# Gated cross-attention, then two-expert token routing and expert feed-forward layers

A Trainium2 kernel in raw Bass, and a series of changes to it. Each change is traced through the code, then its result is given.

The kernel handles eight batches of 512 tokens: it projects queries, keys and values, computes attention in 52 steps per batch, and routes every token to two experts whose rows are scattered to `routed`. Each engine has its own program, and hand-placed semaphores are the only ordering between engines. PSUM is split into six `scores` banks, one `acc` bank that accumulates weighted values, and one `spare` bank that serves the small side jobs in `FILL_AT`. The last batch has its own `last` function on each engine, which reuses the `scores` banks for transposes and output projections in two halves of two tiles. The second phase, `experts`, walks blocks of 128 routed rows and reuses `scores` as `ps_hidden` and `ps_y` and `spare` as `ps_rows`.

## The inputs

The reference program's inputs, by name, type and shape:

~~~text
x: float32 [8, 512, 256]
ctx_1024: float32 [8, 1601, 256]
g_xattn: float32 [1]
g_ffn: float32 [1]
L0_xattn_Wq: float32 [256, 256]
L0_xattn_Wk: float32 [256, 256]
L0_xattn_Wv: float32 [256, 256]
L0_xattn_Wo: float32 [256, 256]
L0_ffn_router_w: float32 [8, 256]
L0_ffn_w1: float32 [8, 256, 1024]
L0_ffn_w2: float32 [8, 1024, 256]
~~~

## The kernel

This version passes the check below. Parts that the changes do not touch are left out, as marked.

~~~python
from contextlib import ExitStack
import numpy as np
import concourse.bass as bass
from concourse import mybir
ALU = mybir.AluOpType
ACT = mybir.ActivationFunctionType
AX = mybir.AxisListType
F32 = mybir.dt.float32
BF16 = mybir.dt.bfloat16
I32 = mybir.dt.int32
U32 = mybir.dt.uint32
SP_ENGINE = mybir.EngineType.SP
DVE_ENGINE = mybir.EngineType.DVE
P = 128
B, N, D = 8, 512, 256
L = 1601
H = 16
DH = D // H
E, HID = 8, 1024
EPS = 1e-5
PLAN_STEPS = 17
KC = D // P
NT = N // P
LT = (L + P - 1) // P
GH = 4
G = H // GH
STEPS = G * LT
UNITS = 2 * STEPS
RING = 4
SLOTS = 3
K_PART = (0, 0, 0, 1, 1, 1, 2, 2)
Q_PART = (0, 1, 2, 0, 1, 2, 0, 1)
BLOCKS = len(K_PART)
KCHUNK = 4
KCOLS = [(L * i) // KCHUNK for i in range(KCHUNK + 1)]
KCMAX = max(KCOLS[i + 1] - KCOLS[i] for i in range(KCHUNK))
CHUNKS = KC + KC * KCHUNK
VF = (LT + 1) // 2
TOKENS = B * N
ROW = D + 2
BLK = 128
PAD_ROWS = N + BLK
REGION = TOKENS + BLK
SPARE = E * REGION
NBLK = (2 * TOKENS) // BLK + E - 1
HC = HID // P
LOADS = 16 * 2 * BLOCKS
FILL_AT = {
    1: ("next", "k", 0), 3: ("next", "k", 1), 4: ("tail", "o_turn", 3), 5: ("tail", "attn_turn", 1),
    7: ("tail", "out_proj", 0), 9: ("tail", "out_proj", 1), 11: ("next", "k", 2), 13: ("next", "k", 3),
    15: ("next", "k", 4), 16: ("cur", "o_turn", 0), 18: ("next", "k", 5), 19: ("tail", "row_turn", 0),
    20: ("tail", "row_turn", 1), 22: ("tail", "logits", 0), 24: ("next", "k", 6), 26: ("next", "k", 7),
    27: ("next", "x_turn", 0), 28: ("next", "x_turn", 1), 29: ("cur", "o_turn", 1), 31: ("next", "q", 0),
    33: ("next", "q", 1), 35: ("next", "v", 0), 37: ("next", "v", 1), 38: ("tail", "prefix", 0),
    40: ("next", "v", 2), 42: ("next", "v", 3), 44: ("next", "v", 4), 46: ("next", "v", 5),
    47: ("next", "v", 6), 48: ("cur", "attn_turn", 0), 49: ("cur", "o_turn", 2),
}
LAST_BATCH_FILL_AT = {**FILL_AT, 44: ("tail", "pads", 0)}
HALVED = ("k", "q", "v", "own_v", "out_proj")
LAST_V = (("v", VF - 1), ("own_v", VF - 1))
FIRST_BATCH_FILL_AT = {
    1: ("cur", "own_v", 3), 3: ("cur", "own_v", 4), 5: ("cur", "own_v", 5), 6: ("cur", "own_v", 6),
    11: ("next", "k", 0), 13: ("next", "k", 1), 15: ("next", "k", 2), 16: ("cur", "o_turn", 0),
    18: ("next", "k", 3), 20: ("next", "k", 4), 22: ("next", "k", 5), 24: ("next", "k", 6), 26: ("next", "k", 7),
    27: ("next", "x_turn", 0), 28: ("next", "x_turn", 1), 29: ("cur", "o_turn", 1), 31: ("next", "q", 0),
    33: ("next", "q", 1), 35: ("next", "v", 0), 37: ("next", "v", 1), 39: ("next", "v", 2), 41: ("next", "v", 3),
    42: ("cur", "o_turn", 2), 44: ("next", "v", 4), 46: ("next", "v", 5), 47: ("next", "v", 6),
    48: ("cur", "attn_turn", 0),
}
EARLY = (("k", 0), ("k", 1), ("x_turn", 0), ("x_turn", 1), ("k", 2), ("q", 0), ("k", 3), ("k", 4), ("k", 5), ("k", 6),
         ("k", 7), ("q", 1), ("v", 0), ("v", 1), ("v", 2))
EARLY_SPLIT = [piece for piece in EARLY if piece[0] in ("k", "q")]
EARLY_COPIED = [piece for piece in EARLY if piece[0] not in ("k", "q")]
BANKS_EARLY = 8
WARM_TURNS = 24
ORDER = [KC + i for i in range(KC * KCHUNK)] + list(range(KC))
LOGITS = 22
ROUTE = 25
PLACE = 39
OUT = 9
STATS_X = (7, 11, 12, 13)
CENTRE_X = 17
class Iteration:
    def __init__(self, b, tail=True, cur=True, nxt=True):
        self.b, self.tail, self.cur, self.next = b, tail, cur, nxt
        has = {"tail": tail, "cur": cur, "next": nxt}
        self.ahead = nxt and not (b + 2 >= B)
        self.table = FIRST_BATCH_FILL_AT if b == 0 else LAST_BATCH_FILL_AT if b == B - 1 else FILL_AT
        order = [self.table[s] for s in sorted(self.table) if has[self.table[s][0]]]
        self.number = {(name, i): n for n, (_, name, i) in enumerate(order)}
        self.fills = len(order)
        full = len(FILL_AT)
        ahead = sum(1 for kind, _, _ in FILL_AT.values() if kind == "next")
        self.base = 0 if b == 0 else len(FIRST_BATCH_FILL_AT) + (b - 1) * full
    def fill(self, s):
        if s not in self.table:
            return None
        kind, name, i = self.table[s]
        return (name, i) if {"tail": self.tail, "cur": self.cur, "next": self.next}[kind] else None
    def halves(self, s):
        now, after = self.fill(s), self.fill(s + 1)
        begun = after and after[0] in HALVED and after not in LAST_V
        assert not (begun and now) or now[0] in HALVED
        if now:
            split = now[0] in HALVED and now not in LAST_V
            return [(now, (1,) if split else (0, 1))]
        return [(after, (0,))] if begun else []
    def chunk(self, name, i):
        c = i if name == "q" else KC + i
        return c, ORDER.index(c), columns(name, i)
    def made(self, name, i):
        return self.base + self.number[(name, i)] + 1
def columns(name, i):
    return N if name == "q" else KCOLS[i % KCHUNK + 1] - KCOLS[i % KCHUNK]
def over_batches(eng, run):
    run(Iteration(0, tail=False))
    for b in range(1, B - 1):
        run(Iteration(b))
    run(Iteration(B - 1, nxt=False))
def wait(eng, sem, value):
    if not (isinstance(value, int) and value <= 0):
        eng.wait_ge(sem, value)
def wait_apart(eng, sem, value, passed):
    eng.wait_ge(sem, value)
    eng.sem_inc(passed, 1)
class Chain:
    def __init__(self, eng, sem, before):
        self.eng, self.sem, self.n, self.any = eng, sem, before, False
    def __call__(self, ins):
        self.n, self.any = self.n + 1, True
        ins.then_inc(self.sem, 1)
    def settle(self):
        if self.any:
            self.eng.wait_ge(self.sem, self.n)
def in_turn(chain, steps):
    chain.settle()
    next(steps, None)
def rows_of(lt):
    return min(P, L - lt * P)
def attention_and_routing(nc, ctx, block, keep, x, ctx_t, g_xattn, g_ffn, wq_t, wk_t, wv_t, wo_t, router_t,
                          w1, w2, out, routed, q_parts_dram, k_parts_dram):
    ident, tri, ones, pad_row, plan = (keep[name] for name in ("ident", "tri", "ones", "pad_row", "plan"))
    w1_all, w2_all, pads_in, expert_in = (keep[name] for name in ("w1_all", "w2_all", "pads_in", "expert_in"))
    x_rows = x.rearrange("b (t p) c -> b p t c", p=P)
    out_rows = out[0:TOKENS, :].rearrange("(b t p) c -> b p t c", p=P, t=NT)
    ctx_rows = ctx_t.rearrange("b (k p) l -> b p k l", p=P)
    def sb(name, shape, dt=F32):
        return ctx.enter_context(nc.sbuf_tensor(name, shape, dt))
    def sem(name):
        return ctx.enter_context(nc.semaphore(name))
# ... lines 151 to 215 left out
    EARLY_PART = 3 * N // 2
    half_tiles = [range(2 * half, 2 * half + 2) for half in range(2)]
    half_cols = [slice(half * N // 2, (half + 1) * N // 2) for half in range(2)]
    scores = ctx.enter_context(nc.psum_tensor("scores", [P, 2 * SLOTS, N], F32))
    acc = ctx.enter_context(nc.psum_tensor("acc", [P, N], F32))
    spare = ctx.enter_context(nc.psum_tensor("spare", [P, N], F32))
    def early_bank(n):
        return (*(scores[:, i, :] for i in range(2 * SLOTS)), spare[:, :], acc[:, :])[n % BANKS_EARLY]
    wq_in, wk_in, wv_in, wo_in = (sem(f"{w}_in") for w in ("wq", "wk", "wv", "wo"))
    gates_in = sem("gates_in")
# ... lines 226 to 264 left out
    place_step = sem("place_step")
    rows_out = sem("rows_out")
    x2_stored = sem("x2_stored")
    centred1 = sem("centred1")
# ... lines 269 to 287 left out
    pads_known = sem("pads_known")
    keep.update(room=room, projections=projections, q_stack=q_stack, parts=parts, row_t=row_t, scores=scores, spare=spare,
                plan_step=plan_step, rows_out=rows_out, x2_stored=x2_stored, last_placed=last_placed)
    passed_sp, passed_dve, passed_pool = (sem(f"passed_{e}") for e in ("sp", "dve", "pool"))
    ROUTE_STEPS, PLACE_STEPS = 25, 6
    DVE_SETUP = 6 + 2 * E
    def load_w1(eng, e):
        eng.dma_start(w1_all[:, e * KC * HID:(e + 1) * KC * HID].rearrange("p (k h) -> p k h", k=KC),
                      w1[e].rearrange("(k p) h -> p k h", p=P)).then_inc(expert_in[e], 16)
    def load_q_block(eng, arrived, b, g, blk):
        eng.dma_start(q_stack[slice(blk, P, BLOCKS), g, :, :],
                      q_parts_dram[b % 2, Q_PART[blk], g * GH * DH:(g + 1) * GH * DH, :].rearrange(
                          "(h c) n -> c h n", c=DH)).then_inc(arrived, 16)
    def load_k_block(eng, arrived, b, g, blk, cols=slice(0, L)):
        eng.dma_start(k_stack[slice(blk, P, BLOCKS), g, :, cols],
                      k_parts_dram[b % 2, K_PART[blk], g * GH * DH:(g + 1) * GH * DH, cols].rearrange(
                          "(h c) n -> c h n", c=DH)).then_inc(arrived, 16)
    def stacks_by(b, g):
        return b * LOADS - (LOADS if b > 0 and g == 0 else 0)
    HALFWAY = KCOLS[KCHUNK // 2]
# ... lines 308 to 317 left out
    def stored_early(eng, *pieces):
        for piece in pieces:
            eng.wait_ge(early_stored[EARLY_SPLIT.index(piece)], 16)
# ... lines 321 to 333 left out
        def load_stacks(b, g):
            for blk in range(BLOCKS):
                load_q_block(sp, stack_in[g], b, g, blk)
                load_k_block(sp, stack_in[g], b, g, blk)
        def load_x(it):
            sp.wait_ge(fill_taken, it.made("x_turn", 1))
            sp.dma_start(x_in[:, :, :], x_rows[it.b + 2]).then_inc(x_loaded, 16)
        def load_ctx(it):
            sp.wait_ge(fill_taken, it.made("v", VF - 1))
            sp.dma_start(ctx_sb[:, :, :], ctx_rows[it.b + 2]).then_inc(ctx_loaded, 16)
        def first():
            sp.dma_start(x_in[:, :, :], x_rows[0]).then_inc(x_loaded, 16)
            for c in range(KCHUNK):
                cols = slice(KCOLS[c], KCOLS[c + 1])
                sp.dma_start(ctx_sb[:, :, cols], ctx_rows[0][:, :, cols]).then_inc(early_ctx[c], 16)
            for w_sb, w, w_in in ((wv_sb, wv_t, wv_in), (wo_sb, wo_t, wo_in), (router_sb, router_t, wo_in)):
                sp.dma_start(w_sb[:, :, :], w.rearrange("(k p) n -> p k n", p=P)).then_inc(w_in, 16)
            for i in range(3):
                store_early(sp, "k", i)
            stored_early(sp, ("k", 0), ("k", 1))
            for blk in range(BLOCKS):
                load_k_block(sp, early_k_in[0], 0, 0, blk, slice(0, HALFWAY))
            store_early(sp, "k", 3)
            stored_early(sp, ("k", 2), ("k", 3))
            for blk in range(BLOCKS):
                load_k_block(sp, early_k_in[1], 0, 0, blk, slice(HALFWAY, L))
            stored_early(sp, ("q", 0))
            load_stacks(0, 1)
            sp.wait_ge(early_copied, KC)
            sp.dma_start(x_in[:, :, :], x_rows[1]).then_inc(x_loaded, 16)
# ... lines 364 to 405 left out
        def load_w1_behind(group):
            for e in range(E):
                if min(G, -(-(e + 1) * KC * HID // (GH * L // 2))) == group:
                    load_w1(sp, e)
# ... lines 410 to 417 left out
        def last():
            b = B - 1
            for group in range(1, G + 1):
                sp.wait_ge(scores_ready, b * UNITS + group * 2 * LT)
                load_w1_behind(group)
                if group == G - 1:
                    write_pads()
            sp.wait_ge(vz_ready, B * STEPS)
            sp.wait_ge(pv_done, B * STEPS)
            for e in range(E):
                sp.dma_start(w2_all[:, e * HC * D:(e + 1) * HC * D].rearrange("p (k c) -> p k c", k=HC),
                             w2[e].rearrange("(k p) c -> p k c", p=P)).then_inc(expert_in[e], 16)
            sp.wait_ge(last_x2_ready, NT)
            sp.dma_start(out_rows[b], x2[:, :, :]).then_inc(x2_stored, 16)
        first()
        over_batches(sp, run)
        last()
        sp.wait_ge(x2_stored, B * 16)
    @block.tensor
    def _(pe):
        def turn_x(bank, i):
            for t in range(NT):
                mm = pe.transpose(bank[:, t * P:(t + 1) * P], x_in[:, t, i * P:(i + 1) * P], ident[:, :])
            return mm
        def project_q(bank, i, halves):
            for k in halves:
                mm = pe.matmul(bank[:, :], wq_sb[:, k, i * P:(i + 1) * P], x_t[:, k, :], start=(k == 0), stop=(k == KC - 1))
            return mm
        def project_k(bank, i, halves):
            m, c = i // KCHUNK, i % KCHUNK
            for k in halves:
                mm = pe.matmul(bank[:, 0:KCOLS[c + 1] - KCOLS[c]], wk_sb[:, k, m * P:(m + 1) * P],
                               ctx_sb[:, k, KCOLS[c]:KCOLS[c + 1]], start=(k == 0), stop=(k == KC - 1))
            return mm
        def project_v(bank, i, halves):
            for lt in (2 * i + h for h in halves if 2 * i + h < LT):
                r = rows_of(lt)
                for k in range(KC):
                    mm = pe.matmul(bank[0:r, (lt % 2) * D:(lt % 2 + 1) * D], ctx_sb[:, k, lt * P:lt * P + r],
                                   wv_sb[:, k, :], start=(k == 0), stop=(k == KC - 1))
            return mm
        def first():
            pe.wait_ge(constants, 1)
            for _ in range(WARM_TURNS):
                pe.transpose(acc[:, 0:P], ones[:, :], ident[:, :])
            for n, (name, i) in enumerate(EARLY):
                if n >= BANKS_EARLY:
                    before = EARLY[n - BANKS_EARLY]
                    if before in EARLY_SPLIT:
                        pe.wait_ge(early_split, EARLY_SPLIT.index(before) + 1)
                    else:
                        pe.wait_ge(early_copied, EARLY_COPIED.index(before) + 1)
                if (name, i) == ("k", 0):
                    pe.wait_ge(wk_in, 16)
                if name == "k" and i < KCHUNK:
                    pe.wait_ge(early_ctx[i], 16)
                if (name, i) == ("x_turn", 0):
                    pe.wait_ge(constants, 1)
                    pe.wait_ge(xn_ready, 2)
                if (name, i) == ("q", 0):
                    pe.wait_ge(wq_in, 16)
                    pe.wait_ge(early_copied, KC)
                if (name, i) == ("v", 0):
                    pe.wait_ge(wv_in, 16)
                bank = early_bank(n)
                if name == "k":
                    mm = project_k(bank, i, (0, 1))
                elif name == "q":
                    mm = project_q(bank, i, (0, 1))
                elif name == "v":
                    mm = project_v(bank, i, (0, 1))
                else:
                    mm = turn_x(bank, i)
                mm.then_inc(early_ready, 1)
        def fill(it, name, i, halves):
            b = it.b
            if 0 not in halves:
# ... lines 495 to 510 left out
            elif name == "o_turn":
                pe.wait_ge(acc_taken, b * G + i + 1 if i < G - 1 else b * G)
                for t in range(NT):
                    mm = pe.transpose(spare[:, t * P:(t + 1) * P], o_acc[:, t * P:(t + 1) * P], ident[:, :])
            elif name == "attn_turn":
                for t in range(NT):
                    mm = pe.transpose(spare[:, t * P:(t + 1) * P], attn[:, t, i * P:(i + 1) * P], ident[:, :])
            elif name == "out_proj":
                if i == 0:
# ... lines 520 to 524 left out
            elif name == "row_turn":
                pe.wait_ge(rows_ready, 2 * b)
                for t in range(NT):
                    mm = pe.transpose(spare[:, t * P:(t + 1) * P], routed_rows[:, 0, t, i * P:(i + 1) * P], ident[:, :])
            elif name == "logits":
                for t in range(NT // 2, NT):
# ... lines 531 to 533 left out
            elif name == "pads":
                mm = pe.matmul(spare[:, 0:E], ones[:, :], seen[:, :], start=True, stop=True)
            else:
                pe.wait_ge(route_step, b * ROUTE_STEPS)
                pe.matmul(spare[:, 0:NT * E], tri[:, :], chosen[:, :, :], start=True, stop=False)
                mm = pe.matmul(spare[:, 0:NT * E], ones[:, :], seen_at[:, :, :], start=False, stop=True)
            if 1 in halves:
                mm.then_inc(fill_ready, 1)
# ... lines 542 to 547 left out
        def unit_scores(b, s, p):
# ... lines 549 to 564 left out
            for j in (2 * p, 2 * p + 1):
                r = rows_of(lt)
                mm = pe.matmul(scores[0:r, 2 * (u % SLOTS) + j % 2, :], k_stack[:, g, j, lt * P:lt * P + r],
                               q_stack[:, g, j, :], start=True, stop=True)
            mm.then_inc(scores_ready, 1)
        def weigh(b, s):
# ... lines 571 to 575 left out
            for j in range(GH):
                mm = pe.matmul(acc[32 * j:32 * j + 32, :], vz[0:r, s % RING, j, :], probs[0:r, s % RING, j, :],
                               start=(lt == 0), stop=(lt == LT - 1))
            mm.then_inc(pv_done, 1)
# ... lines 580 to 590 left out
                    weigh(it.b, s - 2)
                if s < 2 and it.tail:
                    weigh(it.b - 1, STEPS + s - 2)
        def last():
            b = B - 1
            fills = Iteration(b, nxt=False)
            def project(t, k):
                return pe.matmul(scores[:, 2 + (t + 2) % NT, 0:D], attn_t[:, k, t * P:(t + 1) * P], wo_sb[:, k, :],
                                 start=(k == 0), stop=(k == KC - 1))
            weigh(b, STEPS - 2)
            pe.wait_ge(fill_taken, fills.base + fills.fills)
            pe.wait_ge(exp_done, B * UNITS - 2)
            for t in half_tiles[0]:
                project(t, 0)
            weigh(b, STEPS - 1)
            pe.wait_ge(exp_done, B * UNITS)
            for t in half_tiles[1]:
                project(t, 0)
            for half in range(2):
                pe.wait_ge(acc_taken, B * G + half)
                for t in half_tiles[half]:
                    mm = pe.transpose(scores[:, half, t * P:(t + 1) * P], o_acc[:, t * P:(t + 1) * P], ident[:, :])
                mm.then_inc(last_o_turned, 1)
            for half in range(2):
                pe.wait_ge(last_attn_ready, half + 1)
                for t in half_tiles[half]:
                    mm = pe.transpose(scores[:, half, t * P:(t + 1) * P], attn[:, t, P:2 * P], ident[:, :])
                mm.then_inc(last_attn_turned, 1)
            for half in range(2):
                pe.wait_ge(last_attn_copied, half + 1)
                for t in half_tiles[half]:
                    project(t, 1).then_inc(last_projected, 1)
            for half in range(2):
                pe.wait_ge(rows_ready, 2 * b + half + 1)
                for k in range(KC):
                    for t in half_tiles[half]:
                        mm = pe.transpose(scores[:, 2 * half + k, t * P:(t + 1) * P], routed_rows[:, 0, t, k * P:(k + 1) * P], ident[:, :])
                    mm.then_inc(last_rows_turned, 1)
                pe.wait_ge(last_row_t_by_act, 2 + half)
                if half == 1:
                    pe.wait_ge(last_row_t_by_dve, 1)
                for t in half_tiles[half]:
                    for k in range(KC):
                        mm = pe.matmul(spare[:, t * E:(t + 1) * E], row_t[:, k, t * P:(t + 1) * P],
                                       router_sb[:, k, :], start=(k == 0), stop=(k == KC - 1))
            mm.then_inc(last_logits_ready, 1)
            pe.wait_ge(last_chosen, 1)
            pe.matmul(spare[:, 0:NT * E], tri[:, :], chosen[:, :, :], start=True, stop=False)
            pe.matmul(spare[:, 0:NT * E], ones[:, :], seen[:, :].unsqueeze(1).to_broadcast([P, NT, E]), start=False, stop=False)
            for t in range(NT - 1):
                mm = pe.matmul(spare[:, (t + 1) * E:NT * E], ones[:, :],
                               chosen[:, t, :].unsqueeze(1).to_broadcast([P, NT - 1 - t, E]), start=False, stop=(t == NT - 2))
            mm.then_inc(last_prefixed, 1)
            pe.matmul(acc[:, 0:E], ones[:, :], seen[:, :], start=True, stop=False)
            for t in range(NT):
                mm = pe.matmul(acc[:, 0:E], ones[:, :], chosen[:, t, :], start=False, stop=(t == NT - 1))
            mm.then_inc(counted, 1)
        first()
        over_batches(pe, run)
        last()
    @block.scalar
    def _(act):
        def first():
            act.dma_start(wk_sb[:, :, :], wk_t.rearrange("(k p) n -> p k n", p=P)).then_inc(wk_in, 16)
            act.dma_start(wq_sb[:, :, :], wq_t.rearrange("(k p) n -> p k n", p=P)).then_inc(wq_in, 16)
            for g_sb, g_in in ((gx, g_xattn), (gf, g_ffn)):
                act.dma_start(g_sb[:, :], g_in.partition_broadcast(P)).then_inc(gates_in, 16)
            act.wait_ge(dve_setup, DVE_SETUP)
            act.wait_ge(gates_in, 32)
            act.activation(tgx[:, :], gx[:, :], ACT.Tanh).then_inc(tanh_ready, 1)
            act.activation(tgf[:, :], gf[:, :], ACT.Tanh).then_inc(tanh_ready, 1)
            for n, (name, i) in enumerate(EARLY):
                act.wait_ge(early_ready, n + 1)
                bank = early_bank(n)
                if name in ("q", "k"):
                    cols = columns(name, i)
                    act.activation(early_parts[:, EARLY_SPLIT.index((name, i)), 0, 0:cols], bank[:, 0:cols], ACT.Copy,
                                   scale=D ** -0.5 if name == "q" else 1.0).then_inc(high_ready, 1)
                elif name == "x_turn":
                    act.copy(x_t[:, i, :], bank[:, :]).then_inc(early_copied, 1)
                else:
                    act.copy(v_ones[:, 0, 2 * i:2 * i + 2, :, 0:DH],
                             bank[:, :].rearrange("p (t h c) -> p t h c", t=2, h=H)).then_inc(early_copied, 1)
        def take(it, name, i):
            b = it.b
            if name in ("q", "k"):
                c, at, n = it.chunk(name, i)
                act.wait_ge(fill_ready, it.made(name, i))
                wait(act, parts_stored[c % 2], (b * (CHUNKS // 2) + at // 2) * 16)
                act.activation(parts[:, c % 2, 0, 0:n], spare[:, 0:n], ACT.Copy,
# ... lines 681 to 695 left out
        def last():
            for half in range(2):
                act.wait_ge(last_attn_turned, half + 1)
                act.copy(attn_t[:, 1, half_cols[half]], scores[:, half, half_cols[half]]).then_inc(last_attn_copied, 1)
            for half, k in ((0, 0), (0, 1), (1, 0)):
                act.wait_ge(last_rows_turned, 2 * half + k + 1)
                act.copy(row_t[:, k, half_cols[half]], scores[:, 2 * half + k, half_cols[half]]).then_inc(last_row_t_by_act, 1)
            act.wait_ge(last_logits_shifted, 1)
            act.activation(prob[:, 1, :, :], prob[:, 0, :, :], ACT.Exp).then_inc(route_exp, 1)
        def run(it):
            b = it.b
            for s in range(STEPS):
# ... lines 708 to 717 left out
                for p in range(2):
# ... lines 719 to 724 left out
                    for j in (2 * p, 2 * p + 1):
                        e = act.activation(probs[0:r, s % RING, j, :], scores[0:r, 2 * (u % SLOTS) + j % 2, :],
                                           ACT.Exp, bias=negmax[0:r, u % 4, j % 2:j % 2 + 1],
                                           accum_out=z[0:r, s % RING, j:j + 1])
# ... lines 729 to 735 left out
    def _(dve):
# ... lines 737 to 743 left out
        def bc(ap):
            return ap.unsqueeze(2).to_broadcast([P, NT, E])
# ... lines 746 to 757 left out
        def first():
            dve.wait_ge(x_loaded, 16)
            for t in range(NT):
                dve.bn_stats(stats1[:, t, :], x_in[:, t, :]).then_inc(stats_done, 1)
            dve.wait_ge(stats_done, NT)
            for t in range(NT):
                dve.bn_aggr(mv1[:, t, :], stats1[:, t, :]).then_inc(mv_ready, 1)
            dve.wait_ge(rstd_step, 2)
            for t in range(NT):
                row = dve.tensor_scalar(x_in[:, t, :], x_in[:, t, :], mv1[:, t, 0:1], rstd1[:, 1, t:t + 1],
                                        ALU.subtract, ALU.mult)
                if t % 2:
                    row.then_inc(xn_ready, 1)
            for at, (name, i) in enumerate(EARLY_SPLIT):
                n = EARLY.index((name, i))
                cols = columns(name, i)
                high, middle, low = (early_parts[:, at, part, 0:cols] for part in range(3))
                dve.wait_ge(high_ready, at + 1)
                dve.scalar_tensor_tensor(out=resid[:, at % 2, 0:cols], in0=early_bank(n)[:, 0:cols],
                                         scalar=D ** -0.5 if name == "q" else 1.0, in1=high,
                                         op0=ALU.mult, op1=ALU.subtract).then_inc(early_split, 1)
                dve.wait_ge(early_split, at + 1)
                dve.tensor_copy(middle, resid[:, at % 2, 0:cols]).then_inc(middle_ready, 1)
                dve.wait_ge(middle_ready, at + 1)
                dve.tensor_tensor(low, resid[:, at % 2, 0:cols], middle, ALU.subtract).then_inc(parts_ready, 1)
# ... lines 783 to 868 left out
        def reciprocals(b, s):
            r = rows_of(s % LT)
            dve.wait_ge(exp_done, b * UNITS + 2 * s + 2)
            dve.reciprocal(rz[0:r, s % RING, :], z[0:r, s % RING, :]).then_inc(rz_ready, 1)
        def take_acc(b, g):
            dve.wait_ge(pv_done, b * STEPS + (g + 1) * LT)
            dve.tensor_copy(o_acc[:, :], acc[:, :]).then_inc(acc_taken, 1)
        def run(it):
            b = it.b
            for s in range(STEPS):
                for p in range(2):
                    if it.cur:
                        u = 2 * s + p
                        r = rows_of(s % LT)
                        dve.wait_ge(scores_ready, b * UNITS + u + 1)
                        dve.tensor_reduce(negmax[0:r, u % 4, :], scores[0:r, 2 * (u % SLOTS):2 * (u % SLOTS) + 2, :],
                                          AX.X, ALU.max, negate=True).then_inc(negmax_ready, 1)
                    if p == 1 and s == 1 and it.tail:
# ... lines 887 to 927 left out
        def last():
# ... lines 929 to 931 left out
            for cols in half_cols:
                dve.tensor_copy(o_acc[:, cols], acc[:, cols]).then_inc(acc_taken, 1)
            for half in range(2):
                turned_o = scores[:, half, :].rearrange("p (t j c) -> p t j c", t=NT, j=GH)
                tiles = slice(2 * half, 2 * half + 2)
                dve.wait_ge(last_o_turned, half + 1)
# ... lines 938 to 943 left out
            for half in range(2):
                for t in half_tiles[half]:
                    dve.wait_ge(last_projected, t + 1)
                    dve.scalar_tensor_tensor(out=x2[:, t, :], in0=scores[:, 2 + (t + 2) % NT, 0:D], scalar=tgx[:, 0:1],
                                             in1=x2[:, t, :], op0=ALU.mult, op1=ALU.add).then_inc(last_x2_ready, 1)
                for t in half_tiles[half]:
                    dve.wait_ge(last_x2_ready, t + 1)
                    dve.bn_stats(stats2[:, t, :], x2[:, t, :]).then_inc(stats2_done, 1)
                for t in half_tiles[half]:
                    dve.wait_ge(stats2_done, b * NT + t + 1)
                    dve.bn_aggr(mv2[:, t, :], stats2[:, t, :]).then_inc(mv2_ready, 1)
            dve.wait_ge(rows_out, b * 2 * NT * 16 + 16)
            for half in range(2):
                dve.wait_ge(rstd2_step, 2 * (b + half + 1))
# ... lines 958 to 961 left out
            dve.wait_ge(last_rows_turned, 4)
            dve.tensor_copy(row_t[:, 1, half_cols[1]], scores[:, 3, half_cols[1]]).then_inc(last_row_t_by_dve, 1)
            logits = spare[:, 0:NT * E].rearrange("p (t e) -> p t e", t=NT)
            dve.wait_ge(last_logits_ready, 1)
# ... lines 966 to 969 left out
            def chain(ins):
                routing(ins)
                routing.settle()
# ... lines 973 to 999 left out
        def chain(ins):
            steps(ins)
            steps.settle()
        dve.wait_ge(counted, 1)
        chain(dve.tensor_copy(count[:, :], acc[:, 0:E]))
        chain(dve.tensor_scalar(count_up[:, :], count[:, :], float(BLK - 1), None, ALU.add))
        chain(dve.tensor_scalar(blocks_i[:, :], count_up[:, :], BLK.bit_length() - 1, None, ALU.logical_shift_right))
# ... lines 1007 to 1024 left out
    def _(pool):
        pool.memset(ident[:, :], 0.0).then_inc(keep["built"], 1)
        pool.memset(tri[:, :], 1.0).then_inc(keep["built"], 1)
        pool.memset(ones[:, :], 1.0).then_inc(keep["built"], 1)
        pool.memset(pad_row[:, 0:D + 1], 0.0).then_inc(keep["built"], 1)
        pool.iota(token[:, :], pattern=[[P, NT]], base=0, channel_multiplier=1,
# ... lines 1031 to 1035 left out
        pool.wait_ge(keep["built"], 7)
        pool.affine_select(out=ident[:, :], in_=ident[:, :], compare_op=ALU.not_equal, fill=1.0, base=0,
                           pattern=[[-1, P]], channel_multiplier=1).then_inc(keep["built"], 1)
        pool.affine_select(out=tri[:, :], in_=tri[:, :], compare_op=ALU.is_gt, fill=0.0, base=0,
# ... lines 1040 to 1048 left out
        def by_row(op, out, in0, factor, half):
            t = slice(2 * half, 2 * half + 2)
            return pool.tensor_tensor(out[:, t, 0:D], in0[:, t, 0:D], factor[:, t].unsqueeze(2).to_broadcast([P, 2, D]), op)
        def first():
            pool.wait_ge(mv_ready, NT)
            one_over_deviation(mv1, rstd1, rstd_step, 0)
            store_early(pool, "q", 0)
            stored_early(pool, ("q", 0))
            for blk in range(BLOCKS):
                load_q_block(pool, early_q_in, 0, 0, blk)
            for i in range(KCHUNK, 2 * KCHUNK):
                store_early(pool, "k", i)
            store_early(pool, "q", 1)
            pool.dma_start(out[TOKENS:TOKENS + P, :], pad_row[:, 0:D]).then_inc(rows_out, 16)
            pool.wait_ge(early_copied, len(EARLY_COPIED))
        def weigh_values(b, s):
# ... lines 1065 to 1071 left out
        def run(it):
            b = it.b
            for s in range(STEPS):
# ... lines 1075 to 1082 left out
                if it.tail and s == OUT + 4:
                    wait_apart(pool, mv2_ready, b * NT, passed_pool)
                    one_over_deviation(mv2, rstd2, rstd2_step, (b - 1) * 2)
                    pool.wait_ge(rows_out, (b - 1) * 2 * NT * 16 + 16)
                if it.tail and s in (OUT + 4, OUT + 5):
                    by_row(ALU.subtract, routed_rows[:, 1, :, :], x2, mv2[:, :, 0], s - OUT - 4).then_inc(centred2, 1)
# ... lines 1089 to 1116 left out
                if it.tail and STEPS - 2 * NT <= s:
# ... lines 1118 to 1121 left out
                    pool.indirect_dma_start(
                        out=routed, out_offset=bass.IndirectOffsetOnAxis(place[:, k, t:t + 1], 0),
                        in_=routed_rows[:, k, t, :], in_offset=None).then_inc(rows_out, 16)
        def last():
            b = B - 1
            weigh_values(b, STEPS - 1)
            for half in range(2):
                tiles = slice(2 * half, 2 * half + 2)
                pool.wait_ge(mv2_ready, b * NT + 2 * (half + 1))
                pool.tensor_scalar(rstd2[:, 0, tiles], mv2[:, tiles, 1], EPS, None, ALU.add).then_inc(rstd2_step, 1)
                pool.wait_ge(rstd2_step, 2 * (b + half) + 1)
                pool.tensor_tensor(rstd2[:, 1, tiles], rstd2[:, 0, tiles], minus_half[:, tiles], ALU.pow).then_inc(rstd2_step, 1)
            for half in range(2):
                tiles = slice(2 * half, 2 * half + 2)
                pool.wait_ge(rows_ready, 2 * b + half + 1)
                pool.tensor_copy(routed_rows[:, 1, tiles, 0:D], routed_rows[:, 0, tiles, 0:D]).then_inc(rows1_ready, 1)
            pool.wait_ge(rows1_ready, 2 * B)
            pool.wait_ge(pads_in, (E + 1) * 16)
            pool.wait_ge(last_placed, 1)
            for k in range(2):
                for t in range(NT):
                    pool.indirect_dma_start(
                        out=routed, out_offset=bass.IndirectOffsetOnAxis(place[:, k, t:t + 1], 0),
                        in_=routed_rows[:, k, t, :], in_offset=None).then_inc(rows_out, 16)
        first()
        over_batches(pool, run)
        last()
def experts(nc, ctx, block, keep, routed, out):
    ident, plan, w1_all, w2_all = (keep[name] for name in ("ident", "plan", "w1_all", "w2_all"))
    pads_in, expert_in = keep["pads_in"], keep["expert_in"]
    MIDDLE = NBLK - 5
    BANKS = HC * BLK // 512
    HB = HC // BANKS
    assert MIDDLE % 2 == 0 and BLK == P
    def sb(name, shape, dt=F32):
        return ctx.enter_context(nc.sbuf_tensor(name, shape, dt))
    def sem(name):
        return ctx.enter_context(nc.semaphore(name))
# ... lines 1160 to 1165 left out
    ps_rows = keep["spare"]
    ps_hidden = keep["scores"][:, 0:2 * BANKS, :]
    ps_y = keep["scores"][:, 2 * BANKS:2 * BANKS + 2, :]
    rows_in = [sem(f"rows_in_{slot}") for slot in range(2)]
    experts_here = sem("experts_here")
    w1_ready = sem("w1_ready")
    w2_ready = sem("w2_ready")
    turned = sem("turned")
# ... lines 1174 to 1190 left out
    def _(sp):
        sp.wait_ge(pads_in, (E + 1) * 16)
        sp.wait_ge(keep["plan_step"], PLAN_STEPS)
        sp.wait_ge(keep["rows_out"], B * 2 * NT * 16 + 16)
        def load(j, slot):
            at = nc.values_load(plan[0:1, bass.ds(j + NBLK, 1)], engines=[SP_ENGINE], min_val=0, max_val=SPARE)
            wait(sp, rows_taken, j - 1)
            wait(sp, gates_taken, j - 1)
            sp.dma_start(rows[:, slot, :], routed[bass.ds(at, BLK), :]).then_inc(rows_in[slot], 16)
# ... lines 1200 to 1206 left out
    def _(pe):
        def turn(j, slot):
            pe.wait_ge(rows_in[slot], (j // 2 + 1) * 16)
            wait(pe, rows_taken, j)
            for k in range(KC):
                mm = pe.transpose(ps_rows[:, k * BLK:(k + 1) * BLK], rows[:, slot, k * P:(k + 1) * P], ident[:, :])
            mm.then_inc(turned, 1)
        def first(j, slot):
            pe.wait_ge(rows_taken, j + 1)
            pe.wait_ge(w1_ready, j + 1)
            wait(pe, gelu_done, (j - 1) * BANKS)
            for h in range(HC):
                for k in range(KC):
                    mm = pe.matmul(ps_hidden[:, slot * BANKS + h // HB, (h % HB) * BLK:(h % HB + 1) * BLK],
                                   w1_sb[:, slot, k * HID + h * P:k * HID + (h + 1) * P],
                                   rows_t[:, slot, k * BLK:(k + 1) * BLK], start=(k == 0), stop=(k == KC - 1))
                if h % HB == HB - 1:
                    mm.then_inc(hidden_ready, 1)
        def second(j, slot):
            pe.wait_ge(w2_ready, j + 1)
            wait(pe, scaled, j - 1)
            for h in range(HC):
                if h % HB == 0:
                    pe.wait_ge(gelu_done, j * BANKS + h // HB + 1)
                mm = pe.matmul(ps_y[:, slot, 0:D], hidden[:, slot, h * BLK:(h + 1) * BLK],
                               w2_sb[:, slot, h * D:(h + 1) * D], start=(h == 0), stop=(h == HC - 1))
            mm.then_inc(y_ready, 1)
        def run(j, slot, last):
            first(j, slot)
            if not last:
                turn(j + 1, 1 - slot)
            second(j - 1, 1 - slot)
        pe.wait_ge(keep["last_placed"], 1)
        turn(0, 0)
        first(0, 0)
        turn(1, 1)
        over_blocks(pe, run)
        second(NBLK - 1, (NBLK - 1) % 2)
    @block.scalar
    def _(act):
        def run(j, slot, last):
            for q in range(BANKS):
                act.wait_ge(hidden_ready, j * BANKS + q + 1)
                if q == 0:
                    wait(act, y_ready, j - 1)
                act.activation(hidden[:, slot, q * 512:(q + 1) * 512], ps_hidden[:, slot * BANKS + q, :],
                               ACT.Gelu).then_inc(gelu_done, 1)
        run(0, 0, False)
        over_blocks(act, run)
    @block.vector
    def _(dve):
        def expert(j):
            e = nc.values_load(plan[0:1, bass.ds(j, 1)], engines=[DVE_ENGINE], min_val=0, max_val=E - 1)
            wait_apart(dve, experts_here, e + 1, passed_dve)
            return e
        def take_w1(j, slot, e):
            wait(dve, hidden_ready, (j - 1) * BANKS)
            dve.tensor_copy(w1_sb[:, slot, :], w1_all[:, bass.ds(e * (KC * HID), KC * HID)]).then_inc(w1_ready, 1)
        def take_w2(j, slot, e):
            wait(dve, y_ready, j - 1)
            dve.tensor_copy(w2_sb[:, slot, :], w2_all[:, bass.ds(e * (HC * D), HC * D)]).then_inc(w2_ready, 1)
        def take_rows(j, slot):
            dve.wait_ge(turned, j + 1)
            dve.tensor_copy(rows_t[:, slot, :], ps_rows[:, 0:KC * BLK]).then_inc(rows_taken, 1)
        def take_gates(j, slot):
            wait(dve, added, (j - 1) * 16)
            dve.wait_ge(rows_in[slot], (j // 2 + 1) * 16)
            dve.tensor_copy(gate_token[:, slot, :], rows[:, slot, D:ROW]).then_inc(gates_taken, 1)
        def scale(j, slot):
            dve.wait_ge(y_ready, j + 1)
            dve.wait_ge(gates_taken, j + 1)
            wait(dve, added, (j - 1) * 16)
            dve.tensor_scalar(result[:, slot, :], ps_y[:, slot, 0:D], gate_token[:, slot, 0:1], None,
                              ALU.mult).then_inc(scaled, 1)
        def run(j, slot, last):
# ... lines 1282 to 1302 left out
    def _(pool):
# ... lines 1304 to 1306 left out
        pool.wait_ge(keep["x2_stored"], B * 16)
        pool.wait_ge(keep["rows_out"], B * 2 * NT * 16 + 16)
        def add(j, slot):
            pool.wait_ge(scaled, j + 1)
# ... lines 1311 to 1318 left out
def flamingo_block(nc, x, ctx_t, g_xattn, g_ffn, wq_t, wk_t, wv_t, wo_t, router_t, w1, w2, out):
    routed = nc.dram_tensor("routed", (SPARE + BLK, ROW), F32, kind="Internal").ap()
    q_parts_dram = nc.dram_tensor("q_parts", (2, 3, D, N), BF16, kind="Internal").ap()
    k_parts_dram = nc.dram_tensor("k_parts", (2, 3, D, L), BF16, kind="Internal").ap()
    with ExitStack() as ctx:
        keep = {name: ctx.enter_context(nc.sbuf_tensor(name, [P, n], dt))
                for name, n, dt in (("ident", P, F32), ("tri", P, F32), ("ones", P, F32), ("pad_row", ROW, F32),
                                    ("plan", 3 * NBLK, I32), ("w1_all", E * KC * HID, F32),
                                    ("w2_all", E * HC * D, F32))}
        for name in ("built", "pads_in"):
            keep[name] = ctx.enter_context(nc.semaphore(name))
        keep["expert_in"] = [ctx.enter_context(nc.semaphore(f"expert_in_{e}")) for e in range(E)]
# ... lines 1331 to 1334 left out
def kernel(**inputs):
# ... lines 1336 to 1338 left out
    def turned(a):
        return np.ascontiguousarray(np.swapaxes(np.asarray(a), -1, -2))
# ... lines 1341 to 1355 left out
    args = [nc.dram_tensor(f"in_{name}", a.shape, mybir.dt.from_np(a.dtype), kind="ExternalInput").ap()
            for name, a in given]
    out = nc.dram_tensor("out", (TOKENS + P, D), F32, kind="ExternalOutput").ap()
# ... lines 1359 to 1362 left out
~~~

## The check

Each version is built for the chip and then run in the instruction-level simulator with its race detector on. The run must end, and the outputs must be finite and agree with the reference within bounds. A version can fail by a data race (a PSUM bank conflict among them), a semaphore race, a deadlock, NaN or inf, wrong values, a read of memory that it has not written, or a refusal by the build. The simulator fills memory that was never written with NaN and refuses most reads of bytes that still belong to an earlier tile.

## Change 1, to the kernel above

This one passes the check and is taken as given; some later changes start from it.

~~~diff
--- before.py
+++ after.py
@@ -73,6 +73,7 @@
 EARLY_COPIED = [piece for piece in EARLY if piece[0] not in ("k", "q")]
 BANKS_EARLY = 8
 WARM_TURNS = 24
+WARM_PROJECTED, WARM_ROUTING, WARM_ROWS = 12, 20, 20
 ORDER = [KC + i for i in range(KC * KCHUNK)] + list(range(KC))
 LOGITS = 22
 ROUTE = 25
@@ -456,10 +457,12 @@
                     mm = pe.matmul(bank[0:r, (lt % 2) * D:(lt % 2 + 1) * D], ctx_sb[:, k, lt * P:lt * P + r],
                                    wv_sb[:, k, :], start=(k == 0), stop=(k == KC - 1))
             return mm
+        def keep_warm(bank, turns):
+            for _ in range(turns):
+                pe.transpose(bank[:, 0:P], ones[:, :], ident[:, :])
         def first():
             pe.wait_ge(constants, 1)
-            for _ in range(WARM_TURNS):
-                pe.transpose(acc[:, 0:P], ones[:, :], ident[:, :])
+            keep_warm(acc, WARM_TURNS)
             for n, (name, i) in enumerate(EARLY):
                 if n >= BANKS_EARLY:
                     before = EARLY[n - BANKS_EARLY]
@@ -620,6 +623,7 @@
                 pe.wait_ge(last_attn_copied, half + 1)
                 for t in half_tiles[half]:
                     project(t, 1).then_inc(last_projected, 1)
+            keep_warm(scores[:, 0, :], WARM_PROJECTED)
             for half in range(2):
                 pe.wait_ge(rows_ready, 2 * b + half + 1)
                 for k in range(KC):
@@ -1237,6 +1241,9 @@
                 turn(j + 1, 1 - slot)
             second(j - 1, 1 - slot)
         pe.wait_ge(keep["last_placed"], 1)
+        pe.wait_ge(w1_ready, 1)
+        for _ in range(WARM_ROWS):
+            pe.transpose(ps_y[:, 1, 0:P], keep["ones"][:, :], ident[:, :])
         turn(0, 0)
         first(0, 0)
         turn(1, 1)
~~~

## Change 2, on top of change 1

This one passes the check and is taken as given; a later change starts from it.

~~~diff
--- before.py
+++ after.py
@@ -638,6 +638,7 @@
                         mm = pe.matmul(spare[:, t * E:(t + 1) * E], row_t[:, k, t * P:(t + 1) * P],
                                        router_sb[:, k, :], start=(k == 0), stop=(k == KC - 1))
             mm.then_inc(last_logits_ready, 1)
+            keep_warm(acc, WARM_ROUTING)
             pe.wait_ge(last_chosen, 1)
             pe.matmul(spare[:, 0:NT * E], tri[:, :], chosen[:, :, :], start=True, stop=False)
             pe.matmul(spare[:, 0:NT * E], ones[:, :], seen[:, :].unsqueeze(1).to_broadcast([P, NT, E]), start=False, stop=False)
@@ -1241,9 +1242,6 @@
                 turn(j + 1, 1 - slot)
             second(j - 1, 1 - slot)
         pe.wait_ge(keep["last_placed"], 1)
-        pe.wait_ge(w1_ready, 1)
-        for _ in range(WARM_ROWS):
-            pe.transpose(ps_y[:, 1, 0:P], keep["ones"][:, :], ident[:, :])
         turn(0, 0)
         first(0, 0)
         turn(1, 1)
~~~

## Change 3, on top of change 2

~~~diff
--- before.py
+++ after.py
@@ -623,7 +623,6 @@
                 pe.wait_ge(last_attn_copied, half + 1)
                 for t in half_tiles[half]:
                     project(t, 1).then_inc(last_projected, 1)
-            keep_warm(scores[:, 0, :], WARM_PROJECTED)
             for half in range(2):
                 pe.wait_ge(rows_ready, 2 * b + half + 1)
                 for k in range(KC):
@@ -638,7 +637,6 @@
                         mm = pe.matmul(spare[:, t * E:(t + 1) * E], row_t[:, k, t * P:(t + 1) * P],
                                        router_sb[:, k, :], start=(k == 0), stop=(k == KC - 1))
             mm.then_inc(last_logits_ready, 1)
-            keep_warm(acc, WARM_ROUTING)
             pe.wait_ge(last_chosen, 1)
             pe.matmul(spare[:, 0:NT * E], tri[:, :], chosen[:, :, :], start=True, stop=False)
             pe.matmul(spare[:, 0:NT * E], ones[:, :], seen[:, :].unsqueeze(1).to_broadcast([P, NT, E]), start=False, stop=False)
@@ -650,6 +648,8 @@
             for t in range(NT):
                 mm = pe.matmul(acc[:, 0:E], ones[:, :], chosen[:, t, :], start=False, stop=(t == NT - 1))
             mm.then_inc(counted, 1)
+            pe.wait_ge(rows_out, (2 * NT * B - 1) * 16 + 16)
+            keep_warm(scores[:, 5, :], WARM_ROWS)
         first()
         over_batches(pe, run)
         last()
~~~

The change removes the warm-up transposes into `scores[:, 0, :]` and `acc` from `last`, and adds a `rows_out` wait followed by `WARM_ROWS` transposes into `scores[:, 5, :]` after `counted`. Two things are to be checked: whether the last reads of `scores[:, 5, :]` precede those transposes, and whether `rows_out` can reach the awaited value only through a fixed set of finished transfers.

In `last`, `scores[:, 5, :]` receives tile 1 of the output projection, since 2 + (1 + 2) % 4 = 5. Its reader is the `scalar_tensor_tensor` into `x2[:, 1, :]`. The vector engine awaits `last_x2_ready` 2 before `bn_stats` of that tile, and only later issues the `row_t` copy that raises `last_row_t_by_dve`. The tensor engine passes `pe.wait_ge(last_row_t_by_dve, 1)` before the second half's logits, so the bank is free when the transposes after `counted` begin.

The pad row and the 56 scatters issued before Pool's `last` bring `rows_out` to 16 + 56 · 16 = 912. The two nested loops of Pool's `last` then queue eight scatters on that one semaphore, and no wait separates them. The added line asks for 63 · 16 + 16 = 1024, while all eight reach 1040. By the Trainium skill, "DMA: Bandwidth & Descriptors", transfers in flight on one semaphore can fill each other's count. Any seven transfers' worth of increments from the eight meets 1024, so the wait is a semaphore race. The transposes behind it read only `ones` and `ident`, and `turn` has its own wait on `rows_in`, whose loads wait for 1040, so a chip would not be harmed.

Verdict: it fails with a semaphore race.

Result: the version failed with a semaphore race.

~~~text
SemaphoreRace: PE (I-6903) waits for semaphore $172 rows_out >= 1024, which can be met by Pool (I-16122) (incremented it to 928), Pool (I-16125) (incremented it to 944), Pool (I-16128) (incremented it to 960), Pool (I-16131) (incremented it to 976), Pool (I-16134) (incremented it to 992), Pool (I-16137) (incremented it to 1008), Pool (I-16140) (incremented it to 1024) and also by Pool (I-16125) (incremented it to 944), Pool (I-16128) (incremented it to 960), Pool (I-16131) (incremented it to 976), Pool (I-16134) (incremented it to 992), Pool (I-16137) (incremented it to 1008), Pool (I-16140) (incremented it to 1024), Pool (I-16143) (incremented it to 1040): on hardware the wait may pass after either.
~~~

## Change 4, on top of change 1

~~~diff
--- before.py
+++ after.py
@@ -623,7 +623,6 @@
                 pe.wait_ge(last_attn_copied, half + 1)
                 for t in half_tiles[half]:
                     project(t, 1).then_inc(last_projected, 1)
-            keep_warm(scores[:, 0, :], WARM_PROJECTED)
             for half in range(2):
                 pe.wait_ge(rows_ready, 2 * b + half + 1)
                 for k in range(KC):
@@ -638,6 +637,7 @@
                         mm = pe.matmul(spare[:, t * E:(t + 1) * E], row_t[:, k, t * P:(t + 1) * P],
                                        router_sb[:, k, :], start=(k == 0), stop=(k == KC - 1))
             mm.then_inc(last_logits_ready, 1)
+            keep_warm(acc, WARM_ROUTING)
             pe.wait_ge(last_chosen, 1)
             pe.matmul(spare[:, 0:NT * E], tri[:, :], chosen[:, :, :], start=True, stop=False)
             pe.matmul(spare[:, 0:NT * E], ones[:, :], seen[:, :].unsqueeze(1).to_broadcast([P, NT, E]), start=False, stop=False)
~~~

The change removes the warm-up transposes into `scores[:, 0, :]` and adds `WARM_ROUTING` transposes into `acc` between `last_logits_ready` and the `last_chosen` wait, keeping those before `turn(0, 0)`. Two things are to be checked: whether the copies of `acc` into `o_acc` finish before the transposes write `acc`, and whether the sums signalled by `counted` are independent of what the transposes leave there.

The vector engine's `last` copies `acc` to `o_acc` once per entry of `half_cols`, each with `.then_inc(acc_taken, 1)`. `fill` awaits `b * G + i + 1` for groups below the last, which is 31 for group 2 of batch 7, so the two halves are increments 32 and 33. The tensor engine awaits exactly `B * G + half`, 32 and then 33, before transposing each half of `o_acc`. Those waits stand before `project(t, 1)` and the logits, so both copies have completed when the 20 transposes write `acc[:, 0:P]`.

The transposes leave values in columns 0 to 127, and the count uses columns 0 to 7. Its first matmul, with `seen`, has `start=True`; four more with `chosen` have `start=False`. The Trainium skill, "PSUM — Partial Sum Buffer", states that such a first matmul clears the written bits of the bank over the quadrants it covers and overwrites its outputs. The output spans all 128 partitions, so the four additions land only on the `seen` sum. `counted` rides on the last matmul, and the vector engine's copy into `count` reads only `acc[:, 0:E]`.

Verdict: it passes the check.

Result: the version passed the check.

## Change 5, on top of change 1

~~~diff
--- before.py
+++ after.py
@@ -638,6 +638,7 @@
                         mm = pe.matmul(spare[:, t * E:(t + 1) * E], row_t[:, k, t * P:(t + 1) * P],
                                        router_sb[:, k, :], start=(k == 0), stop=(k == KC - 1))
             mm.then_inc(last_logits_ready, 1)
+            keep_warm(acc, WARM_ROUTING)
             pe.wait_ge(last_chosen, 1)
             pe.matmul(spare[:, 0:NT * E], tri[:, :], chosen[:, :, :], start=True, stop=False)
             pe.matmul(spare[:, 0:NT * E], ones[:, :], seen[:, :].unsqueeze(1).to_broadcast([P, NT, E]), start=False, stop=False)
~~~

The change adds `WARM_ROUTING` transposes into `acc` between the `last_logits_ready` increment and the `last_chosen` wait, keeping the existing warm-up runs. Two things are to be checked: whether the expert counts later accumulated in `acc[:, 0:E]` discard everything the transposes wrote, and whether both `acc_taken` increments for the final halves are awaited before the transposes begin.

The 20 transposes write `acc[:, 0:P]`, which includes the eight columns of `acc[:, 0:E]`. After `last_chosen`, the tensor engine fills `spare` and then runs `pe.matmul(acc[:, 0:E], ones[:, :], seen[:, :], start=True, stop=False)`. That first matmul of the group overwrites the eight columns on all 128 partitions, and the four with `chosen` add to it under `start=False`. Matmuls complete in program order, so no warm-up write can follow the sum. `counted` is attached to the fifth matmul, and the vector engine's copy into `count` reads only those eight columns.

Before that, the last readers of `acc` are the two `half_cols` copies into `o_acc`. Groups are numbered four per batch, and `b * G + i + 1` gives 31 for group 2 of batch 7, so the copies make 32 and 33. The loop `pe.wait_ge(acc_taken, B * G + half)` awaits both values, each before transposing its half of `o_acc`. It stands well above `mm.then_inc(last_logits_ready, 1)`, so the transposes begin after both increments and meet no reader.

Verdict: it passes the check.

Result: the version passed the check.
